# A change to a kernel

A Trainium2 kernel in Tile for eight cores. Each change is traced through the code before it is run; then its result is given, and at the end why.

## The inputs

From the reference program:

~~~python
kernel_name = 'mk_prb_d2_jaxref_r4_605626'
~~~

The reference program's inputs, by name, type and shape, before any split over the cores:

~~~text
L0_attn_x: bfloat16 [2, 2048, 256]
L0_attn_Wq: bfloat16 [256, 256]
L0_attn_bq: bfloat16 [256]
L0_attn_Wk: bfloat16 [256, 256]
L0_attn_bk: bfloat16 [256]
L0_attn_Wv: bfloat16 [256, 256]
L0_attn_bv: bfloat16 [256]
L0_attn_Wo: bfloat16 [256, 256]
L0_attn_bo: bfloat16 [256]
L0_ffn_router_w: bfloat16 [8, 256]
L0_ffn_w1: bfloat16 [8, 256, 512]
L0_ffn_w2: bfloat16 [8, 512, 256]
L1_attn_Wq: bfloat16 [256, 256]
L1_attn_bq: bfloat16 [256]
L1_attn_Wk: bfloat16 [256, 256]
L1_attn_bk: bfloat16 [256]
L1_attn_Wv: bfloat16 [256, 256]
L1_attn_bv: bfloat16 [256]
L1_attn_Wo: bfloat16 [256, 256]
L1_attn_bo: bfloat16 [256]
L1_ffn_Wg: bfloat16 [8, 256]
L1_ffn_W1: bfloat16 [8, 512, 256]
L1_ffn_W2: bfloat16 [8, 256, 512]
L1_ffn_W3: bfloat16 [8, 512, 256]
~~~

## The kernel

This version passes the check below. Parts that the changes do not touch are left out, as marked.

~~~python
import numpy as np
import concourse.bass as bass
import concourse.tile as tile
from concourse import mybir
from concourse.libnrt import PhysicalAddress, get_dma_mask_from_physical, logical_to_physical_core_id
from concourse.kernels.custom_comms.mesh import (
    tile_mesh_allgather_device,
    tile_mesh_alltoall_device,
)
F32, F16, BF16 = mybir.dt.float32, mybir.dt.float16, mybir.dt.bfloat16
ALU, ACT, AX = mybir.AluOpType, mybir.ActivationFunctionType, mybir.AxisListType
ALL8 = ("core_a", "core_b", "hbm")
GROUPS = [list(range(8))]
NE, NT, CAP, KSEL = 8, 4, 64, 512
CAP0 = 56
ROUNDS = 7
EPS = 1e-5
def input_shard_spec():
    return {
        "L0_attn_x": ("core_a", ("core_b", "hbm"), None),
        "L1_ffn_W1": (ALL8, None, None),
        "L1_ffn_W2": (ALL8, None, None),
        "L1_ffn_W3": (ALL8, None, None),
    }
def _consts():
# ... lines 26 to 33 left out
    step = np.tile(np.repeat(r, 9), (128, 1))
# ... lines 35 to 43 left out
    ).astype(np.float32)
    return c32, percore
def kernel(tc, ins, outs):
    nc = tc.nc
# ... lines 48 to 53 left out
    with ExitStack() as st:
        pool = lambda name, bufs, **k: st.enter_context(tc.tile_pool(name=name, bufs=bufs, **k))
# ... lines 56 to 58 left out
        rot = pool("rot", 3)
        sm = pool("sm", 2)
        psA = pool("psA", 2, space=bass.MemoryType.PSUM)
        psR = pool("psR", 2, space=bass.MemoryType.PSUM)
        psB = pool("psB", 2, space=bass.MemoryType.PSUM)
        psC = pool("psC", 2, space=bass.MemoryType.PSUM)
        def T(p, shape, dt, name, **k):
            return p.tile(shape, dt, name=name, **k)
        def after(inst, prev):
            tc.add_manual_dep(inst.ins, prev.ins.name, mybir.DependencyInfo(mybir.DependencyClass.NoSync, mybir.DependencyReason.DATA))
            return inst
        def preload(func, prev=None):
            inst = s.preload_act_table(func)
            if prev is not None:
                after(inst, prev)
            return inst
        rsh = lambda a, p=128: a.rearrange("(k p) n -> p k n", p=p)
        x = T(act, [128, NT, 256], BF16, "x")
# ... lines 77 to 98 left out
        def load_expert(e):
            sy.dma_start(out=w1s[:, e], in_=rsh(ins["L0_ffn_w1"][e]))
            sy.dma_start(out=w2s[:, e], in_=rsh(ins["L0_ffn_w2"][e]))
# ... lines 102 to 117 left out
        sy.dma_start(out=wo[:, 1], in_=rsh(ins["L1_attn_Wo"][:, :]))
        wqkv1 = T(wts, [128, 2, 768], BF16, "wqkv1")
        for j, n in enumerate(["Wq", "Wk", "Wv"]):
            sy.dma_start(out=wqkv1[:, :, j * 256 : j * 256 + 256], in_=rsh(ins["L1_attn_" + n][:, :]))
        b1r = T(wts, [6, 128], BF16, "b1r")
        for j, n in enumerate(["bq", "bk", "bv"]):
# ... lines 124 to 126 left out
        onest = T(cst, [128, 128], F16, "onest")
        identt = T(cst, [128, 128], F16, "identt")
        trit = T(cst, [128, 128], F16, "trit")
        onesft = T(cst, [128, 128], F32, "onesft")
        identft = T(cst, [128, 128], F32, "identft")
        iott = T(cst, [128, CAP], F16, "iott")
        def diag(o, i, op=ALU.is_equal):
            g.affine_select(out=o[:], in_=i[:], pattern=[[1, 128]], compare_op=op, fill=0.0, base=0, channel_multiplier=-1)
# ... lines 135 to 138 left out
        g.memset(onest[:], 1.0)
        diag(identt, onest)
        diag(trit, onest, ALU.is_gt)
        g.iota(iott[:], pattern=[[1, CAP]], base=0, channel_multiplier=0, allow_small_or_imprecise_dtypes=True)
# ... lines 143 to 145 left out
        def late_constants():
            g.memset(epsg[:], EPS)
            g.memset(onesft[:], 1.0)
            diag(identft, onesft)
            g.memset(z512[:], 1.0 / 512)
            g.memset(phalf[:], 0.5)
            g.tensor_copy(out=hotc[:], in_=hot9)
        hotc = T(cst, [128, 9], F16, "hotc")
        ident, tri, ones, iota, identf, onesf = identt[:], trit[:], onest[:], iott[:], identft[:], onesft[:]
        def ln_stats(src):
            stats = T(sm, [128, 6], F32, "stats", bufs=4)
            v.bn_stats(out=stats[:], in_=src)
            return stats
        def ln_aggr(mv, i, stats):
            v.bn_aggr(out=mv[:, i, :], in_=stats[:])
        def ln_root(mv, rstd, i0, n):
            rs = rstd[:, i0 : i0 + n]
            v.tensor_scalar(out=rs, in0=mv[:, i0 : i0 + n, 1], scalar1=EPS, scalar2=None, op0=ALU.add)
            g.tensor_tensor(out=rs, in0=rs, in1=nhalf[:, 0:n], op=ALU.pow)
        def ln_bias(mv, rstd, i, n=1):
            nb = T(sm, [128, n], F32, "nb")
            v.scalar_tensor_tensor(out=nb[:], in0=mv[:, i : i + n, 0], scalar=-1.0, in1=rstd[:, i : i + n], op0=ALU.mult, op1=ALU.mult)
            return nb
        def ln_act(src, dst, nb, rstd, i, j=0):
            s.activation(out=dst[:, i, :], in_=src, func=ACT.Identity, scale=rstd[:, i : i + 1], bias=nb[:, j : j + 1])
        def ln_apply(src, dst, mv, rstd, i, eng):
            eng.tensor_scalar(out=dst[:, i, :], in0=src, scalar1=mv[:, i, 0:1], scalar2=rstd[:, i : i + 1], op0=ALU.subtract, op1=ALU.mult)
        def warm(n, b=False):
            pw = T((psC, psB)[b], [128, 4, 128], F32, "pw", tag="cb"[b])
            for _ in range(n):
                t.matmul(pw[:], lhsT=onesb[:], rhs=onesb[:].unsqueeze(1).to_broadcast([128, 4, 128]), start=True, stop=True)
        def transpose_pair(dst, src, i0, idn, dt, eng):
            pp = T(psC, [128, 2, 256], dt, "pp", tag="c")
            for ii in range(2):
                for k in range(2):
                    t.transpose(pp[:, k, ii * 128 : ii * 128 + 128], src[:, i0 + ii, k * 128 : k * 128 + 128], idn)
            return eng(dst[:, :, i0 * 128 : i0 * 128 + 256], pp[:])
        vcopy = lambda o, i: v.tensor_copy(out=o, in_=i)
        scopy = lambda o, i: s.copy(out=o, in_=i)
# ... lines 185 to 210 left out
        def new_slots(cap):
            P = T(act, [128, NT, 8, cap], F16, "P%d" % cap, tag="P")
            Pw = T(act, [128, NT, 8, CAP], F16, "Pw")
            PT = T(act, [128, NT, 4, 128], F16, "PT")
            return P, Pw, PT
        def positions(mk, windowed, meanwhile=lambda: None):
            pp = T(psC, [128, NT, 8], F32, "ppos", tag="c")
            t.matmul(f2(pp[:]), lhsT=tri, rhs=f2(mk[:]), start=True, stop=not windowed)
            if windowed:
                t.matmul(pp[:, 1::2, :], lhsT=ones, rhs=mk[:, 0::2, :], start=False, stop=True)
            pos = T(act, [128, NT, 8], F16, "pos")
            pos0 = T(sm, [128, NT, 8], F32, "pos0")
            v.tensor_scalar(out=pos0[:], in0=mk[:], scalar1=-1.0, scalar2=1024.0, op0=ALU.add, op1=ALU.mult)
            meanwhile()
            v.tensor_tensor(out=pos[:], in0=pp[:], in1=pos0[:], op=ALU.add)
            return pos
        def onehot(P, pos, i0, n, eng):
            cap = P.shape[3]
            eng.tensor_tensor(out=P[:, i0 : i0 + n], in0=iota[:, 0:cap].unsqueeze(1).unsqueeze(1).to_broadcast([128, n, 8, cap]), in1=pos[:, i0 : i0 + n].unsqueeze(3).to_broadcast([128, n, 8, cap]), op=ALU.is_equal)
        def weighted(Pw, P, w, i0, n, eng):
            cap = P.shape[3]
            eng.tensor_tensor(out=Pw[:, i0 : i0 + n, :, 0:cap], in0=P[:, i0 : i0 + n], in1=w[:, i0 : i0 + n].unsqueeze(3).to_broadcast([128, n, 8, cap]), op=ALU.mult)
        def slots_t(PT, Pw, i0):
            pt_ = T(psC, [128, 2, 4, 128], F16, "ppt1", tag="c")
            for ii in range(2):
                for q in range(4):
                    t.transpose(pt_[:, ii, q, :], Pw[:, i0 + ii, 2 * q : 2 * q + 2, :].rearrange("p e c -> p (e c)"), ident)
            scopy(PT[:, i0 : i0 + 2], pt_[:])
        ov = T(act, [128, 2, NT, 8], F32, "ov")
        ovi = T(cst, [1, 2], mybir.dt.int32, "ovi")
        def overflow(layer, pos):
            cnt = T(sm, [128, 1], F16, "cnt")
            v.tensor_scalar(out=ov[:, layer], in0=pos[:], scalar1=float((CAP0, CAP)[layer]), scalar2=0.0, op0=ALU.is_ge, op1=ALU.add, accum_out=cnt[:])
            def total():
                pn = T(psC, [1, 1], F32, "pn", tag="c")
                t.matmul(pn[:], lhsT=cnt[:], rhs=onest[:, 0:1], start=True, stop=True)
                return lambda: v.tensor_copy(out=ovi[:, layer : layer + 1], in_=pn[:])
            return total
        def overflowed(layer):
            return nc.values_load(ovi[:, layer : layer + 1], min_val=0, max_val=128 * NT * 8)
        def dense(layer, up, down):
            with tc.For_i(0, NE, 1) as e:
                hd = T((act, wts)[layer], [128, 4, 512], F16, "hd%d" % layer, tag=("ssb", "w1s")[layer])
                for m in range(4):
                    up(bass.ds(e, 1), m, hd[:, m, :])
                for i in range(NT):
                    pd = T(psC, [128, 256], F32, "pd", tag="c")
                    for m in range(4):
                        t.matmul(pd[:], lhsT=hd[:, m, i * 128 : i * 128 + 128], rhs=down(bass.ds(e, 1), m), start=(m == 0), stop=(m == 3))
                    yd = T(rot, [128, 256], F32, "yd", tag="r")
                    v.tensor_scalar(out=yd[:], in0=pd[:], scalar1=ov[:, layer, i, bass.ds(e, 1)], scalar2=None, op0=ALU.mult)
                    t.matmul(res(i), lhsT=identf, rhs=yd[:], start=False, stop=True, skip_group_check=True)
        def rope(i):
            qk4 = qkv[:, i, 0:512].rearrange("p (h j) -> p h j", j=16)[:, :, 0:4].rearrange("p h (a b) -> p h a b", b=2)
            re, im = qk4[:, :, :, 0], qk4[:, :, :, 1]
            co = pc[:, 2 * i : 2 * i + 2].unsqueeze(1).to_broadcast([128, 32, 2])
            si = pc[:, 8 + 2 * i : 10 + 2 * i].unsqueeze(1).to_broadcast([128, 32, 2])
            a1, a2 = (T(sm, [128, 32, 2], F32, n) for n in ("ra1", "ra2"))
            b1, b2 = (T(sm, [128, 32, 2], F32, n) for n in ("rb1", "rb2"))
            g.tensor_tensor(out=a1[:], in0=re, in1=co, op=ALU.mult)
            g.tensor_tensor(out=a2[:], in0=im, in1=si, op=ALU.mult)
# ... lines 272 to 278 left out
        def centre(j, eng):
            pcw = T((psA, psR)[j % 2], [128, 2, 256], F32, "pcw", tag="ar"[j % 2])
            for o in range(2):
                for k in range(2):
                    t.matmul(pcw[:, o, :], lhsT=(cdiag if o == k else coff)[:], rhs=wqkv[:, k, j * 256 : j * 256 + 256], start=(k == 0), stop=(k == 1))
            eng(wc[:, :, j * 256 : j * 256 + 256], pcw[:])
        def project0(i, po_, c0, c1):
            for k in range(2):
                t.matmul(po_, lhsT=xT[:, k, i * 128 : i * 128 + 128], rhs=wc[:, k, c0:c1], start=(k == 0), stop=(k == 1))
        def project0_out(i, po_, c0, c1):
            s.activation(out=qkv[:, i, c0:c1], in_=po_, func=ACT.Copy, scale=rstd0[:, i : i + 1])
        def project0_bias(i, po_, c0, c1):
            v.scalar_tensor_tensor(out=qkv[:, i, c0:c1], in0=po_, scalar=rstd0[:, i : i + 1], in1=bqkv[:, c0:c1], op0=ALU.mult, op1=ALU.add)
        def router_logits(meanwhile):
            lgp = T(psC, [128, NT + 1, 8], F32, "lgp", tag="c")
            for k in range(2):
                t.matmul(lgp[:, NT, :], lhsT=onesb[:], rhs=wrg[:, k, 0:8], start=(k == 0), stop=(k == 1))
# ... lines 296 to 299 left out
            top = T(act, [128, NT, 8], F32, "top")
            wsums = T(sm, [128, 8], F32, "wsums")
            mws = T(sm, [128, NT, 8], F32, "mws")
            v.tensor_copy(out=wsums[:], in_=lgp[:, NT, :])
            v.tensor_tensor(out=mws[:], in0=wsums[:].unsqueeze(1).to_broadcast([128, NT, 8]), in1=mv0[:, :, 0:1].to_broadcast([128, NT, 8]), op=ALU.mult)
            v.tensor_tensor(out=lg[:], in0=lgp[:, 0:NT, :], in1=mws[:], op=ALU.subtract)
            meanwhile()
            for i in range(NT):
                v.max(out=top[:, i, :], in_=lg[:, i, :])
            v.tensor_tensor(out=mk0[:], in0=lg[:], in1=top[:, :, 1:2].to_broadcast([128, NT, 8]), op=ALU.is_ge)
            return lg, top
        def router_exp(lg, top):
            g.tensor_tensor(out=lg[:], in0=lg[:], in1=top[:, :, 0:1].to_broadcast([128, NT, 8]), op=ALU.subtract)
            g.tensor_tensor(out=lg[:], in0=lg[:], in1=rstd0[:].unsqueeze(2).to_broadcast([128, NT, 8]), op=ALU.mult)
            s.activation(out=lg[:], in_=lg[:], func=ACT.Exp)
        def router_weights(lg):
            v.tensor_tensor(out=lg[:], in0=lg[:], in1=mk0[:], op=ALU.mult)
            den = T(sm, [128, NT], F32, "den")
            v.reduce_sum(out=den[:], in_=lg[:], axis=AX.X)
            v.reciprocal(out=den[:], in_=den[:])
            v.tensor_scalar(out=den[:], in0=den[:], scalar1=64.0, scalar2=None, op0=ALU.mult)
            v.tensor_tensor(out=wr[:], in0=lg[:], in1=den[:].unsqueeze(2).to_broadcast([128, NT, 8]), op=ALU.mult)
        def kv_product():
            kvp = T(psC, [128, 2, 128], F32, "kvp", tag="c")
            for h in range(2):
                for i in range(NT):
                    t.matmul(kvp[:, h, :], lhsT=qkv[:, i, 512 + h * 128 : 640 + h * 128], rhs=qkv[:, i, 256 + h * 128 : 384 + h * 128], start=(i == 0), stop=(i == NT - 1))
            kvm = T(sm, [128, 2, 8, 16], F32, "kvm")
            for h in range(2):
                v.tensor_tensor(out=kvm[:, h], in0=kvp[:, h, :].rearrange("p (b j) -> p b j", j=16), in1=blk.unsqueeze(2).to_broadcast([128, 8, 16]), op=ALU.mult)
            kvc = T(act, [128, 2, 16], F32, "kvc")
            v.reduce_sum(out=kvc[:], in_=kvm[:].rearrange("p h b j -> p h j b"), axis=AX.X)
            tile_mesh_allgather_device(tc, kva[:], kvc[:].rearrange("p h j -> p (h j)"), "R p f -> S p R f", replica_groups=GROUPS)
        def own_expert(j):
            pp = T(psB, [128, 1024], BF16, "ppw", tag="b")
            if j < 2:
                for k in range(2):
                    for a in range(4):
                        t.transpose(pp[:, k * 512 + a * 128 : k * 512 + a * 128 + 128], n13[:, j, a, k * 128 : k * 128 + 128], identb[:])
            else:
                for k in range(4):
                    for a in range(2):
                        t.transpose(pp[:, k * 256 + a * 128 : k * 256 + a * 128 + 128], n2[:, a, k * 128 : k * 128 + 128], identb[:])
            return lambda: s.copy(out=mine[:, j, :], in_=pp[:])
        def share_up():
            tile_mesh_allgather_device(tc, share13[:].rearrange("p r j f -> p r (j f)"), mine[:, 0:2].rearrange("p j f -> p (j f)"), "R p f -> S p R f", replica_groups=GROUPS, stream="w")
        def share_down():
            tile_mesh_allgather_device(tc, share2[:], mine[:, 2], "R p f -> S p R f", replica_groups=GROUPS, stream="v")
        bvt = T(cst, [128, 2], BF16, "bvt")
        sq = T(sm, [128, 2, 8], F32, "sq")
        nw = T(sm, [128, 1], F32, "nw")
        def layer1_biases():
            ptb = T(psC, [128, 6], BF16, "ptb", tag="c")
            t.transpose(ptb[:], b1r[:], identb[:6, :6])
            v.tensor_copy(out=bqk1[:], in_=ptb[:, 0:4])
            v.tensor_copy(out=bvt[:], in_=ptb[:, 4:6])
        def gate_weights():
            g.tensor_tensor(out=sq[:], in0=wrg[:, :, 8:16], in1=wrg[:, :, 8:16], op=ALU.mult)
            g.memset(wgrep[:], 0.0)
            for k in range(2):
                for hv in range(2):
                    g.tensor_copy(out=wgrep[:, k, hv, :, :, hv], in_=wrg[:, k, 8:16].unsqueeze(2).to_broadcast([128, 8, 8]))
        def layer1_bo():
            pbo = T(psC, [128, 256], F32, "pbo", tag="c")
            for h in range(2):
                t.matmul(pbo[:], lhsT=bvt[:, h : h + 1].to_broadcast([128, 128]), rhs=wo[:, 1, h, :], start=(h == 0), stop=(h == 1))
            v.tensor_tensor(out=bo1[:], in0=pbo[:], in1=bo2[:, 1, :], op=ALU.add)
        def layer1_bound():
            pnw = T(psC, [128, 8], F32, "pnw", tag="c")
            for k in range(2):
                t.matmul(pnw[:], lhsT=onesf, rhs=sq[:, k, :], start=(k == 0), stop=(k == 1))
            nw8 = T(sm, [128, 8], F32, "nw8")
            v.scalar_tensor_tensor(out=nw8[:], in0=pnw[:], scalar=16.2 * 16.2, in1=pc[:, 24:32], op0=ALU.mult, op1=ALU.mult, accum_out=nw[:])
            g.tensor_tensor(out=nw[:], in0=nw[:], in1=phalf[:], op=ALU.pow)
        def search_grid():
            v.tensor_scalar(out=steps[:].rearrange("p r q -> p (r q)"), in0=stepc, scalar1=nw[:, 0:1], scalar2=None, op0=ALU.mult)
            v.tensor_scalar(out=doffr[:], in0=doff, scalar1=nw[:, 0:1], scalar2=None, op0=ALU.mult)
            v.tensor_scalar(out=th[:, 0:1], in0=offs[:, 0:1], scalar1=-1.0, scalar2=nw[:, 0:1], op0=ALU.add, op1=ALU.mult)
        kvbd = T(sm, [128, 2, 8, 16], BF16, "kvbd")
        kvs = T(sm, [128, 2, 16], F32, "kvs")
        def kv_sum():
            g.tensor_tensor(out=kva[:], in0=kva[:], in1=pc[:, 16:24].unsqueeze(2).to_broadcast([128, 8, 32]), op=ALU.mult)
            v.reduce_sum(out=kvs[:], in_=kva[:].rearrange("p r (h j) -> p h j r", h=2), axis=AX.X)
        def kv_matrix():
            for h in range(2):
                g.tensor_tensor(out=kvbd[:, h], in0=kvs[:, h, :].unsqueeze(1).to_broadcast([128, 8, 16]), in1=blk.unsqueeze(2).to_broadcast([128, 8, 16]), op=ALU.mult)
        def kv_out():
            pm = T(psC, [128, 2, 256], F32, "pm", tag="c")
            for h in range(2):
                t.matmul(pm[:, h, :], lhsT=kvbd[:, h].rearrange("p b j -> p (b j)"), rhs=wo[:, 0, h, :], start=True, stop=True)
            s.activation(out=mm[:], in_=pm[:], func=ACT.Copy, scale=0.25)
        def gather0(i, eng):
            for k in range(2):
                pg = T((psA, psR)[k], [128, 8, CAP0], F32, "pg", tag="ar"[k])
                t.matmul(pg[:].rearrange("p e c -> p (e c)"), lhsT=xn[:, i, k * 128 : k * 128 + 128], rhs=P0[:, i].rearrange("p e c -> p (e c)"), start=True, stop=True)
                eng[k](xg0[:, k, :, i, :], pg[:])
        def up0(e):
            h0 = h0s[e % 4]
            for m2 in range(2):
                ph = T((psA, psR)[m2], [128, 2, NT * CAP0], F32, "ph", tag="ar"[m2])
                for mi in range(2):
                    m = m2 * 2 + mi
                    for k in range(2):
                        t.matmul(ph[:, mi, :], lhsT=w1s[:, e, k, m * 128 : m * 128 + 128], rhs=xg0[:, k, e].rearrange("p i c -> p (i c)"), start=(k == 0), stop=(k == 1))
                r = T(rot, [128, 2 * NT * CAP0], F16, "r")
                s.activation(out=r[:], in_=ph[:].rearrange("p m n -> p (m n)"), func=ACT.Relu, scale=0.125)
                v.tensor_tensor(out=h0[:, m2 * 2 * NT * CAP0 : (m2 * 2 + 2) * NT * CAP0], in0=r[:], in1=r[:], op=ALU.mult)
            return h0
        def down0(q, hs, evac=(scopy, vcopy)):
            for i2 in range(2):
                py = T(psB, [128, 2, 256], F32, "py", tag="b")
                for ii in range(2):
                    i = i2 * 2 + ii
                    for m in range(4):
                        for ee in range(2):
                            last = t.matmul(py[ee * 64 : ee * 64 + 64, ii, :], lhsT=hs[ee][:, (m * NT + i) * CAP0 : (m * NT + i) * CAP0 + 64], rhs=w2s[:, 2 * q + ee, m, :], start=(m == 0), stop=(m == 3))
                evac[i2](ysc0[:, q, i2 * 2 : i2 * 2 + 2, :], py[:])
            return last
        ET = mybir.EngineType
        ordered = {ET.PE, ET.DVE, ET.Activation, ET.Pool}
        with tc.manual_schedule(engines=ordered):
# ... lines 421 to 448 left out
            pos = positions(mk0, False, lambda: ln_apply(x[:, 2, :], xn, mv0, rstd0, 2, v))
            pv = [T(psA, [128, 2, 256], F32, "pv", tag="a")]
            for i in range(2):
                project0(i, pv[0][:, i, :], 512, 768)
            for i in range(2, 4):
                pq[i] = T(psC, [128, 512], F32, "pq", tag="c")
                project0(i, pq[i][:], 0, 512)
            pv.append(T(psB, [128, 2, 256], F32, "pv", tag="b"))
            for i in range(2):
                project0(2 + i, pv[1][:, i, :], 512, 768)
            def project0_done(i):
                (project0_bias if i else project0_out)(i, pq[i][:], 0, 512)
                if i == 0:
                    project0_out(0, pv[0][:, 0, :], 512, 768)
                    g.tensor_tensor(out=qkv[:, i, :], in0=qkv[:, i, :], in1=bqkv[:], op=ALU.add)
                rope(i)
# ... lines 465 to 469 left out
            project0_done(0)
            project0_out(1, pv[0][:, 1, :], 512, 768)
            g.tensor_tensor(out=qkv[:, 1, 512:768], in0=qkv[:, 1, 512:768], in1=bqkv[:, 512:768], op=ALU.add)
            for i in range(NT):
# ... lines 474 to 480 left out
            for i in range(2, 4):
                project0_bias(i, pv[1][:, i - 2, :], 512, 768)
            hs = [up0(0)]
            hs.append(up0(1))
# ... lines 485 to 503 left out
            weighted(Pw0, P0, wr, 2, 2, g)
            slots_t(PT0, Pw0, 0)
            nxt.append(up0(5))
            hs = nxt
            kv_matrix()
            gate_weights()
            for i0 in (0, 2):
                transpose_pair(qT, qkv, i0, ident, F16, (scopy, vcopy)[i0 // 2])
            nxt = [up0(6)]
            layer1_biases()
            slots_t(PT0, Pw0, 2)
            layer1_bo()
            down0(2, hs)
            layer1_bound()
            search_grid()
            kv_out()
            many = overflowed(0)
            nxt.append(up0(7))
            preload(ACT.Sqrt, s.copy(out=epsc[:], in_=epsg[:]))
            resb = [T(psR, [128, 2, 256], F32, "res%d" % j, tag="r") for j in range(2)]
            res = lambda i: resb[i // 2][:, i % 2, :]
            for j in range(2):
                t.matmul(resb[j][:], lhsT=identb[:], rhs=x[:, 2 * j : 2 * j + 2, :], start=True, stop=True)
                t.matmul(resb[j][:], lhsT=onesb[0:1, :], rhs=bo2[0:1, 0, :].unsqueeze(1).to_broadcast([1, 2, 256]), start=False, stop=True, skip_group_check=True)
            for i in range(NT):
                for h in range(2):
                    t.matmul(res(i), lhsT=qT[:, h, i * 128 : i * 128 + 128], rhs=mm[:, h, :], start=False, stop=True, skip_group_check=True)
                for q in range(3):
                    t.matmul(res(i), lhsT=PT0[:, i, q, :], rhs=ysc0[:, q, i, :], start=False, stop=True, skip_group_check=True)
            with tc.If(many > 0):
                for i in (0, 2):
                    transpose_pair(xnT, xn, i, ident, F16, vcopy)
                def up(e, m, hd):
                    pu = T(psB, [128, 512], F32, "pu", tag="b")
                    for k in range(2):
                        t.matmul(pu[:], lhsT=w1s[:, e, k, m * 128 : m * 128 + 128].squeeze(1), rhs=xnT[:, k, :], start=(k == 0), stop=(k == 1))
                    r = T(rot, [128, 512], F16, "rd", tag="r")
                    rf = r[:]
                    s.activation(out=rf, in_=pu[:], func=ACT.Relu, scale=0.125)
                    v.tensor_tensor(out=hd, in0=rf, in1=rf, op=ALU.mult)
                dense(0, up, lambda e, m: w2s[:, e, m, :].squeeze(1))
            down0(3, nxt, (scopy, scopy))
            for i in range(NT):
                t.matmul(res(i), lhsT=PT0[:, i, 3, :], rhs=ysc0[:, 3, i, :], start=False, stop=True, skip_group_check=True)
            own = own_expert(2)
            warm(4)
        xn1 = T(act, [128, NT, 256], F16, "xn1", tag="xn1")
        x1T = T(act, [128, 2, 512], F16, "x1T", tag="xT")
        mv1 = T(act, [128, NT, 2], F32, "mv1")
        rstd1 = T(act, [128, NT], F32, "rstd1")
        sct = T(act, [128, NT, 8], F32, "sct")
        scs = T(act, [128, 256], F32, "scs")
        sce = T(act, [128, 256], F32, "sce")
        q1T = T(act, [128, 2, 512], F16, "q1T")
        k1T = T(act, [128, 2, 512], F16, "k1T")
        v1 = T(act, [128, NT, 8, 33], F16, "v1")
        prob = T(wts, [128, 4, NT, 2, 64], F16, "prob", tag="w2s")
        PTp = T(act, [128, 4, NT, 2, 64], F16, "PTp", tag="qkv")
        nmx = T(act, [128, 4, NT, 2], F32, "nmx")
        ssb = T(act, [128, 4, NT, 2, 64], F32, "ssb")
        sc8 = 32.0 ** -0.5
        psl = {}
        def project(j, h, on_act):
            pq = T((psA, psB)[h], [128, 512], F32, "pq1", tag="ab"[h])
            for k in range(2):
                t.matmul(pq[:], lhsT=wqkv1[:, k, j * 256 + h * 128 : j * 256 + h * 128 + 128], rhs=x1T[:, k, :], start=(k == 0), stop=(k == 1))
            dst, bias = (q1T, k1T)[j], bqk1[:, j * 2 + h : j * 2 + h + 1]
            if on_act:
                s.activation(out=dst[:, h, :], in_=pq[:], func=ACT.Identity, bias=bias)
            else:
                v.tensor_scalar(out=dst[:, h, :], in0=pq[:], scalar1=bias, scalar2=None, op0=ALU.add)
        def project_v(i2):
            pv = T(psB, [128, 2, 256], F32, "pv1", tag="b")
            for ii in range(2):
                i = i2 * 2 + ii
                for k in range(2):
                    t.matmul(pv[:, ii, :], lhsT=x1T[:, k, i * 128 : i * 128 + 128], rhs=wqkv1[:, k, 512:768], start=(k == 0), stop=(k == 1))
            scopy(v1[:, i2 * 2 : i2 * 2 + 2, :, 0:32], pv[:].rearrange("p i (h d) -> p i h d", d=32))
        def scores(rg):
            ps = psl[rg] = T((psA, psB)[rg // 2], [128, NT, 2, 64], F32, "ps", tag="ab"[rg // 2])
            for i in range(NT):
                for hh in range(2):
                    for b in range(2):
                        tok = slice(i * 128 + b * 64, i * 128 + b * 64 + 64)
                        t.matmul(ps[b * 64 : b * 64 + 64, i, hh, :], lhsT=q1T[rg * 32 : rg * 32 + 32, hh, tok], rhs=k1T[rg * 32 : rg * 32 + 32, hh, tok], start=True, stop=True)
        def row_max(rg, half, later=False):
            ii = slice(half * 2, half * 2 + 2)
            v.tensor_reduce(out=nmx[:, rg, ii], in_=ssb[:, rg, ii], axis=AX.X, op=ALU.max)
            sub = lambda: g.tensor_tensor(out=ssb[:, rg, ii], in0=ssb[:, rg, ii], in1=nmx[:, rg, ii].unsqueeze(3).to_broadcast([128, 2, 2, 64]), op=ALU.subtract)
            return sub if later else sub()
        def exps(rg):
            return s.activation(out=prob[:, rg], in_=ssb[:, rg], func=ACT.Exp, scale=sc8)
        def prob_t(rg):
            ppt = T(psA, [128, NT, 2, 64], F16, "ppt", tag="a")
            for i in range(NT):
                for hh in range(2):
                    for b in range(2):
                        pr = slice(b * 64, b * 64 + 64)
                        t.transpose(ppt[pr, i, hh, :], prob[pr, rg, i, hh, :], identt[pr, pr])
            return lambda eng: eng(PTp[:, rg], ppt[:])
        nmax = T(sm, [128, 1], F32, "nmax")
        rsum = T(sm, [128, 1], F32, "rsum")
        ex = T(act, [128, 256], F32, "ex")
        junk = T(act, [128, 256], F32, "junk")
        thr = T(act, [128, 8, 1], F32, "thr")
        tm = T(act, [128, 8, 1], F32, "tm")
        tz = T(act, [128, 8, 1], F32, "tz")
        oN = T(act, [128, NT, 256], F16, "oN")
        aT = T(act, [128, 2, 512], F16, "aT")
        mx2 = T(sm, [1, 1], F32, "mx2")
        mm2 = T(sm, [128, 1], F32, "mm2")
        z1 = T(sm, [128, 1], F32, "z1")
        def count(rd):
            c1 = T(sm, [128, 1], F16, "c1")
            v.tensor_scalar(out=junk[:], in0=sce[:], scalar1=th[:, rd : rd + 1], scalar2=32.0, op0=ALU.is_ge, op1=ALU.add, accum_out=c1[:])
            pcnt = T(psC, [128, 9], F32, "pcnt", tag="c")
            t.matmul(pcnt[:], lhsT=c1[:].to_broadcast([128, 128]), rhs=hotc[:], start=True, stop=True)
            v.tensor_tensor(out=steps[:, rd, 8:9], in0=th[:, rd : rd + 1], in1=doffr[:, rd : rd + 1], op=ALU.add)
            return pcnt
        def narrow(rd, pcnt):
            j9 = T(sm, [128, 9], F32, "j9")
            v.scalar_tensor_tensor(out=j9[:], in0=pcnt[:], scalar=float(KSEL + 512), in1=steps[:, rd, :], op0=ALU.is_ge, op1=ALU.mult, accum_out=th[:, rd + 1 : rd + 2])
        def attn_heads(i):
            po = T(psC, [128, 8, 33], F32, "po", tag="c")
            for hh in range(2):
                for rg in range(4):
                    h = hh * 4 + rg
                    for b in range(2):
                        pr = slice(b * 64, b * 64 + 64)
                        t.matmul(po[pr, h, :], lhsT=PTp[pr, rg, i, hh, :], rhs=v1[pr, i, h, :], start=True, stop=True)
            def finish():
                rz = T(sm, [128, 8], F32, "rz")
                v.reciprocal(out=rz[:], in_=po[:, :, 32])
                v.tensor_tensor(out=oN[:, i, :].rearrange("p (h d) -> p h d", d=32), in0=po[:, :, 0:32], in1=rz[:].unsqueeze(2).to_broadcast([128, 8, 32]), op=ALU.mult)
            return finish
        def attn_out(i):
            for h in range(2):
                t.matmul(res(i), lhsT=aT[:, h, i * 128 : i * 128 + 128], rhs=wo[:, 1, h, :], start=False, stop=True, skip_group_check=True)
        bc = lambda a: a[:, :, 0].unsqueeze(1).to_broadcast([128, NT, 8])
        mk = T(act, [128, NT, 8], F16, "mk")
        wt = T(act, [128, NT, 8], F32, "wt")
        xg = T(act, [128, 2, 2, 8, CAP], F16, "xg1", tag="xg")
        ysc = T(act, [128, 2, 4, 256], F16, "ysc1", tag="ysc")
        fin = T(act, [128, NT, 256], BF16, "fin")
        def gather(w, h, evac, bank="ab"):
            pgs = [T({"a": psA, "b": psB, "c": psC}[bank[k]], [128, 4 * CAP], F32, "pg", tag=bank[k]) for k in range(2)]
            for i in (2 * w, 2 * w + 1):
                for k in range(2):
                    t.matmul(pgs[k][:], lhsT=xn1[:, i, k * 128 : k * 128 + 128], rhs=P[:, i, 4 * h : 4 * h + 4].rearrange("p e c -> p (e c)"), start=(i == 2 * w), stop=(i == 2 * w + 1))
            for k in range(2):
                evac[k](xg[:, w, k, 4 * h : 4 * h + 4].rearrange("p e c -> p (e c)"), pgs[k][:])
        def pair_up(w, q):
            pab = []
            for j in range(2):
                pa = T((psA, psB)[j], [128, 2, 4, CAP], F32, "pf%d" % j, tag="ab"[j])
                for ee in range(2):
                    e = 2 * q + ee
                    for m in range(4):
                        for k in range(2):
                            t.matmul(pa[:, ee, m, :], lhsT=share13[:, e, j, k * 512 + m * 128 : k * 512 + m * 128 + 128], rhs=xg[:, w, k, e, :], start=(k == 0), stop=(k == 1))
                pab.append(pa)
            sl = T(rot, [128, 2, 4, CAP], F32, "sl", bufs=2)
            s.activation(out=sl[:], in_=pab[0][:], func=ACT.Silu)
            h1 = T(rot, [128, 2, 4, CAP], F16, "h1")
            v.scalar_tensor_tensor(out=h1[:], in0=sl[:], scalar=1.0 / 64, in1=pab[1][:], op0=ALU.mult, op1=ALU.mult)
            return h1
        def pair_down(w, q, h1):
            py = T(psC, [128, 256], F32, "py1", tag="c")
            for k in range(4):
                for ee in range(2):
                    t.matmul(py[ee * 64 : ee * 64 + 64, :], lhsT=h1[:, ee, k, :], rhs=share2[:, 2 * q + ee, k * 256 : k * 256 + 256], start=(k == 0), stop=(k == 3))
            scopy(ysc[:, w, q, :], py[:])
        def scatter(i, q):
            t.matmul(res(i), lhsT=PT[:, i, q, :], rhs=ysc[:, i // 2, q, :], start=False, stop=True, skip_group_check=True)
        with tc.manual_schedule(engines=ordered):
            def store(i):
                v.tensor_tensor(out=fin[:, i, :], in0=res(i), in1=bo1[:], op=ALU.add)
            psr = T(psC, [128, 256], F32, "psr", tag="c")
            def gate(hv):
                for k in range(2):
                    t.matmul(psr[:], lhsT=wgrep[:, k, hv].rearrange("p e g h -> p (e g h)"), rhs=x1T[:, k, hv * 256 : hv * 256 + 256], start=(hv + k == 0), stop=(hv + k == 2))
            def root(i0):
                rs = rstd1[:, i0 : i0 + 2]
                s.activation(out=rs, in_=mv1[:, i0 : i0 + 2, 1], func=ACT.Sqrt, bias=epsc[:])
                return lambda: v.reciprocal(out=rs, in_=rs)
            st = [ln_stats(res(i)) for i in (0, 1)]
            for i in (0, 1):
                ln_aggr(mv1, i, st[i])
            recip = root(0)
            st.append(ln_stats(res(2)))
            recip()
            nb = ln_bias(mv1, rstd1, 0, 2)
            ln_act(res(0), xn1, nb, rstd1, 0, 0)
            st.append(ln_stats(res(3)))
            for i in (2, 3):
                ln_aggr(mv1, i, st[i])
            recip = root(2)
            recip()
            ln_act(res(1), xn1, nb, rstd1, 1, 1)
            preload(ACT.Exp, transpose_pair(x1T, xn1, 0, ident, F16, scopy))
            own()
            for i in (2, 3):
                ln_apply(res(i), xn1, mv1, rstd1, i, v)
            warm(2, True)
            transpose_pair(x1T, xn1, 2, ident, F16, vcopy)
            gate(0)
            warm(1, True)
            gate(1)
            v.tensor_copy(out=scs[:], in_=psr[:])
            tile_mesh_alltoall_device(tc, sce[:], scs[:], "R (S q) t -> S (R q) t", {"q": 16}, replica_groups=GROUPS)
            project(1, 0, False)
            project(0, 0, True)
            g.memset(v1[:, :, :, 32:33], 1.0)
            project(0, 1, True)
            project(1, 1, True)
            def collect(rg):
                scores(rg)
                scopy(ssb[:, rg], psl[rg][:])
            evac = {}
            for rd in range(ROUNDS):
                rounds = count(rd)
                if rd == 0:
                    pst = T(psC, [128, NT, 8], F32, "pst", tag="c")
                    for i in range(NT):
                        for k in range(2):
                            t.matmul(pst[:, i, :], lhsT=x1T[:, k, i * 128 : i * 128 + 128], rhs=wrg[:, k, 8:16], start=(k == 0), stop=(k == 1))
                    scopy(sct[:], pst[:])
                    v.tensor_reduce(out=mm2[:], in_=sce[:], axis=AX.X, op=ALU.max)
                    project_v(0)
                if rd == 1:
                    pmx = T(psC, [1, 128], F32, "pmx", tag="c")
                    t.transpose(pmx[:], mm2[:], identf)
                    collect(0)
                    collect(1)
                if rd == 2:
# ... lines 739 to 741 left out
                    collect(3)
                    pbc = T(psC, [128, 1], F32, "pbc", tag="c")
                    t.matmul(pbc[:], lhsT=onesf[0:1, :], rhs=mx2[:], start=True, stop=True)
                if rd == 3:
                    row_max(0, 1)
                    s.activation(out=nmax[:], in_=pbc[:], func=ACT.Copy, scale=-1.0)
                    s.activation(out=ex[:], in_=sce[:], func=ACT.Exp, bias=nmax[:])
                    tile_mesh_allgather_device(tc, tm[:], nmax[:], "R p f -> S p R f", replica_groups=GROUPS, stream="t")
                    exps(0)
                    warm(1)
                if rd == 4:
                    row_max(1, 0)
                    project_v(1)
                if rd == 5:
                    row_max(1, 1)
                    exps(1)
                    evac[0] = prob_t(0)
                    evac[0](scopy)
                    warm(1, True)
                if rd == 6:
                    sub = row_max(2, 0, True)
                narrow(rd, rounds)
            lo = th[:, ROUNDS : ROUNDS + 1]
            tile_mesh_allgather_device(tc, thr[:], lo, "R p f -> S p R f", replica_groups=GROUPS)
            share_down()
            sub()
            v.scalar_tensor_tensor(out=junk[:], in0=sce[:], scalar=lo, in1=ex[:], op0=ALU.is_ge, op1=ALU.mult, accum_out=z1[:])
            row_max(2, 1)
            row_max(3, 0)
            warm(3, True)
            pz = T(psC, [128, 1], F32, "pz", tag="c")
            t.matmul(pz[:], lhsT=z512[:], rhs=z1[:], start=True, stop=True)
            warm(1, True)
            exps(2)
            v.tensor_tensor(out=mk[:], in0=sct[:], in1=thr[:, :, 0].unsqueeze(1).to_broadcast([128, NT, 8]), op=ALU.is_ge)
            pos = positions(mk, True, lambda: v.reciprocal(out=rsum[:], in_=pz[:]))
            prob_t(1)(scopy)
            warm(1, True)
            g.tensor_tensor(out=wt[:], in0=sct[:], in1=bc(tm), op=ALU.add)
            g.tensor_scalar(out=wt[:], in0=wt[:], scalar1=0.0, scalar2=None, op0=ALU.min)
            total = overflow(1, pos)
            flag = total()
            P, Pw, PT = new_slots(CAP)
            half = lambda i, h: v.tensor_tensor(out=P[:, i, 4 * h : 4 * h + 4], in0=iota.unsqueeze(1).to_broadcast([128, 4, CAP]), in1=pos[:, i, 4 * h : 4 * h + 4].unsqueeze(2).to_broadcast([128, 4, CAP]), op=ALU.is_equal)
            half(0, 0)
            half(1, 0)
            flag()
            row_max(3, 1)
            wexp = s.activation(out=wt[:], in_=wt[:], func=ACT.Exp)
            preload(ACT.Silu, exps(3))
            half(0, 1)
            half(1, 1)
            gather(0, 0, (vcopy, vcopy))
            gather(0, 1, (vcopy, vcopy), "cc")
            warm(3, True)
            tile_mesh_allgather_device(tc, tz[:], rsum[:], "R p f -> S p R f", replica_groups=GROUPS, stream="u")
            g.tensor_tensor(out=wt[:], in0=wt[:], in1=bc(tz), op=ALU.mult)
            many = overflowed(1)
            weighted(Pw, P, wt, 0, 2, g)
            with tc.If(many > 0):
                g.tensor_tensor(out=ov[:, 1], in0=ov[:, 1], in1=wt[:], op=ALU.mult)
                def up(e, m, hd):
                    pu = []
                    for j in range(2):
                        pu.append(T((psA, psB)[j], [128, 512], F32, "pu%d" % j, tag="ab"[j]))
                        for k in range(2):
                            t.matmul(pu[j][:], lhsT=share13[:, e, j, k * 512 + m * 128 : k * 512 + m * 128 + 128].squeeze(1), rhs=x1T[:, k, :], start=(k == 0), stop=(k == 1))
                    sl = T(rot, [128, 2, 4, CAP], F32, "sl", bufs=2)
                    sf = sl[:].rearrange("p a b c -> p (a b c)")
                    s.activation(out=sf, in_=pu[0][:], func=ACT.Silu)
                    v.scalar_tensor_tensor(out=hd, in0=sf, scalar=1.0 / 64, in1=pu[1][:], op0=ALU.mult, op1=ALU.mult)
                dense(1, up, lambda e, m: share2[:, e, m * 256 : m * 256 + 256].squeeze(1))
            every = T(wts, [128, 8, NT, 256], BF16, "every", tag="w1s")
            onehot(P, pos, 2, 2, v)
            h1 = pair_up(0, 0)
            weighted(Pw, P, wt, 2, 2, g)
            work = [(w, q) for w in range(2) for q in range(4)]
            for n, (w, q) in enumerate(work):
                if n in (1, 2, 3, 5):
                    i = min(n - 1, 3)
                    attn_heads(i)()
                if n in (4, 6):
                    slots_t(PT, Pw, n - 4)
                nxt = pair_up(*work[n + 1]) if n + 1 < len(work) else None
                if n == 0:
                    prob_t(2)(scopy)
                    prob_t(3)(vcopy)
                if n == 1:
                    gather(1, 0, (scopy, vcopy))
                    gather(1, 1, (scopy, vcopy))
                if n in (3, 6):
                    transpose_pair(aT, oN, (n - 3) // 3 * 2, ident, F16, scopy)
                if n in (4, 7):
                    for i in ((0, 1), (2, 3))[n // 7]:
                        attn_out(i)
                if n == 5:
                    for i in (0, 1):
                        for k in range(4):
                            scatter(i, k)
                    for i in (0, 1):
                        store(i)
                pair_down(w, q, h1)
                if n == 7:
                    for i in (2, 3):
                        for k in range(3):
                            scatter(i, k)
                h1 = nxt
            for i in (2, 3):
                scatter(i, 3)
            for i in (2, 3):
                store(i)
        ov = out.rearrange("b (c i p) d -> p (b c) i d", p=128, i=NT)
        eng = [mybir.EngineType.Pool, mybir.EngineType.SP]
        pieces = [(0, 2), (2, 3), (3, 4)]
        with tc.collective(replica_groups=GROUPS, shared_outs=[every[:]], sems=len(pieces)) as cc:
            for arm in tc.SwitchCoreId(eng, n=256):
                rank = arm.logical % 8
                ph8 = [logical_to_physical_core_id(arm.logical - rank + r, arm.node_id_4, trn_type="TRN2") for r in range(8)]
                masks = [get_dma_mask_from_physical(src_phys=ph8[r], dst_phys=ph8[0]) for r in range(8)]
                if rank:
                    pa_ = PhysicalAddress.from_phys(ph8[0])
                    for j, (a, c) in enumerate(pieces):
                        cc.remote_dma(every[:, rank, a:c, :], fin[:, a:c, :], remote_sem=cc.sems[j], dma_engine_mask=masks[rank], pid=pa_.pnc, routing_id=pa_.rid)
                else:
                    cc.wait_entry_barrier(synchronizes=[every[:]])
                    total = sum(bin(m).count("1") for m in masks[1:])
                    for j, (a, c) in enumerate(pieces):
                        cc.wait_inc(cc.sems[j], total, acquire=[every[:, :, a:c, :]])
                    for j, (a, c) in enumerate(pieces):
                        sy.dma_start(out=ov[:, 0, a:c], in_=fin[:, a:c, :])
                        for i in range(a, c):
                            sy.dma_start(out=ov[:, 1:8, i], in_=every[:, 1:8, i])
~~~

## The check

Each version is built for the chip and then run in the instruction-level simulator with its race detector on. The run must end, and the outputs must be finite and agree with the reference within bounds. A version can fail by a data race, a semaphore race, a deadlock, NaN or inf, wrong values, a read of memory that it has not written, or a refusal by the build. The simulator fills memory that was never written with NaN and refuses most reads of bytes that still belong to an earlier tile. Tile gives a tile its slot at its first write; tiles of one tag take their slots in the order in which the code first writes them, while other ready work may be reordered; a deadlock over slots is found when the kernel is built.

## Change 1, to the kernel above

~~~diff
--- before.py
+++ after.py
@@ -576,8 +576,11 @@
             pv = T(psB, [128, 2, 256], F32, "pv1", tag="b")
             for ii in range(2):
                 i = i2 * 2 + ii
-                for k in range(2):
-                    t.matmul(pv[:, ii, :], lhsT=x1T[:, k, i * 128 : i * 128 + 128], rhs=wqkv1[:, k, 512:768], start=(k == 0), stop=(k == 1))
+                for b in range(2):
+                    tok = slice(i * 128 + b * 64, i * 128 + b * 64 + 64)
+                    for k in range(2):
+                        for hh in range(2):
+                            t.matmul(pv[hh * 64 : hh * 64 + 64, ii, b * 128 : b * 128 + 128], lhsT=x1T[:, k, tok], rhs=wqkv1[:, k, 512 + hh * 128 : 640 + hh * 128], start=(k == 0), stop=(k == 1))
             scopy(v1[:, i2 * 2 : i2 * 2 + 2, :, 0:32], pv[:].rearrange("p i (h d) -> p i h d", d=32))
         def scores(rg):
             ps = psl[rg] = T((psA, psB)[rg // 2], [128, NT, 2, 64], F32, "ps", tag="ab"[rg // 2])
@@ -596,10 +599,7 @@
         def prob_t(rg):
             ppt = T(psA, [128, NT, 2, 64], F16, "ppt", tag="a")
             for i in range(NT):
-                for hh in range(2):
-                    for b in range(2):
-                        pr = slice(b * 64, b * 64 + 64)
-                        t.transpose(ppt[pr, i, hh, :], prob[pr, rg, i, hh, :], identt[pr, pr])
+                t.transpose(ppt[:, i].rearrange("p b q -> p (b q)"), prob[:, rg, i].rearrange("p h k -> p (h k)"), ident[:])
             return lambda eng: eng(PTp[:, rg], ppt[:])
         nmax = T(sm, [128, 1], F32, "nmax")
         rsum = T(sm, [128, 1], F32, "rsum")
@@ -629,8 +629,8 @@
                 for rg in range(4):
                     h = hh * 4 + rg
                     for b in range(2):
-                        pr = slice(b * 64, b * 64 + 64)
-                        t.matmul(po[pr, h, :], lhsT=PTp[pr, rg, i, hh, :], rhs=v1[pr, i, h, :], start=True, stop=True)
+                        pr = slice(hh * 64, hh * 64 + 64)
+                        t.matmul(po[b * 64 : b * 64 + 64, h, :], lhsT=PTp[pr, rg, i, b, :], rhs=v1[pr, i, b * 4 + rg, :], start=True, stop=True)
             def finish():
                 rz = T(sm, [128, 8], F32, "rz")
                 v.reciprocal(out=rz[:], in_=po[:, :, 32])
~~~

### Trace

1. Hunks in order.
   - `project_v`: the `psB` tile `pv` (tag "b") is now filled by 64-partition matmuls over b, k and hh. The copy into `v1` is unchanged.
   - `prob_t`: four 64×64 transposes per i become one 128×128 transpose into `ppt` (`psA`, tag "a"). `PTp` changes layout.
   - `attn_heads`: the operand partitions become `hh * 64`, the output partitions `b * 64`, the PTp index `b`, and the v1 index `b * 4 + rg`. The target is `po` (`psC`, tag "c").
   - No semaphore, tag, tile size or allocation order changes.

2. `project_v`, meaning. With ii=0, b=0, hh=0, `lhsT=x1T[:, k, tok]` holds 64 tokens and `rhs` holds columns 512..640, which are V heads 0 to 3. The output is partitions 0..63, columns 0..128. For hh=1 the rhs is 640..768, heads 4 to 7, on partitions 64..127, same columns. For b=1 the tokens are 64..127 of the block and the columns 128..256. After `rearrange("p i (h d) -> p i h d", d=32)`, `v1[hh*64+key, i, b*4+rg, d]` is V of token i*128+b*64+key for head hh*4+rg. Every partition and column of `pv` is written: 2 halves × 2 ii × 2 b × 128 columns.

3. Does `start=(k == 0)` destroy an open sum in `pv`? The tile is 2·256·4 = 2048 bytes, one bank. The order for one (ii, b) is k0/hh0, k0/hh1, k1/hh0, k1/hh1. By the Trainium skill's PSUM page, a starting matmul clears written bits over the whole bank, but only in the 32-partition quadrants it writes. k0/hh1 clears quadrants 2 and 3, so hh0's bits in quadrants 0 and 1 survive until k1/hh0 adds. The next b starts only after both k=1 matmuls are issued. Clearing leaves the data of finished columns alone, so the sums hold on the first trip, on ii=0/b=1 and on the last.

4. Operand rules here: K is 128, M is 64, N is 128, and the output starts at partition 0 or 64, both legal column tiles. All use the full row extent, so no two row tiles meet in `pv`. The ones column `v1[:, :, :, 32:33]` is set by `g.memset` over all partitions and all eight head indices, so the re-indexing still finds 1.0 there.

5. `prob_t`. `prob[:, rg, i]` is [128, 2, 64] with partitions (b q) and free (hh key), contiguous, flattened to 128 columns. The transpose gives partition hh*64+key and free b*64+q, written as `ppt[:, i]` flattened (b q). F16 in, F16 out, unit step and even length, so the paired 2-byte words are aligned. `ident` is `identt[:]`, a 128×128 F16 view made by `diag(identt, onest)`; the extra `[:]` keeps its shape. All of `ppt` is covered over i=0..3, so `eng(PTp[:, rg], ppt[:])` reads no unwritten byte.

6. Do producer and consumer agree? `PTp[pr, rg, i, b, :]` with `pr` at hh*64 is keys by queries of block b, head hh*4+rg. `v1[pr, i, b * 4 + rg, :]` is that block's V for the same head, keys on the same partitions. The product lands at `po[b*64+q, h, :]` with h = hh*4+rg. That is what `finish` divides by `po[:, :, 32]` and writes to `oN`. The arithmetic closes; wrong indexing is excluded.

7. Does `attn_heads` still keep its PE tiles apart? `po` is 8·33·4 = 1056 bytes, one bank. Every matmul has K=64 and M=64. The row tile follows the operands' start partition, the column tile the output's.
   - Removed lines: row start b*64 and column start b*64, so pairs (0,0) and (64,64). Each row tile had its own quadrants.
   - Added lines: row start hh*64 and column start b*64. For hh=0, rg=0: (0,0), (0,64). For hh=0, rg=3: (0,0), (0,64). For hh=1, rg=0: (64,0), (64,64). Last trip, hh=1, rg=3: (64,0), (64,64).
   Row tiles 0 and 64 therefore both write quadrants 0 and 1 of the same bank, and also both write quadrants 2 and 3.

8. Does anything order them? The boundary is between the hh=0, rg=3 matmuls, columns 99..131 of `po`, and the hh=1, rg=0 matmuls, columns 132..164. The bytes are disjoint, so there is no byte overlap to wait on, and both are on one engine. The Trainium skill's TensorE page says matmuls on distinct row groups run concurrently, starting about 4 ns apart, although they start and complete in program order. The (0,0) matmul of rg=3 precedes (64,0) of the next head by only one other matmul, itself at (0,64). N=33 keeps each streaming longer than those starts are apart.

9. Is that overlap permitted? The PSUM page says different row tiles may not access one bank at the same time, that software must synchronise them, and that two such writes into one bank × quadrant were measured to raise the collision error, or wrong sums at very small widths. Tile orders two TensorE instructions on one tile by queue order alone, which is stated to be enough except across row tiles. No copy, wait or other tile stands between the hh=0 and hh=1 halves. By contrast `scores` keeps one row tile, `rg * 32`, per `ps` bank. The suspicion stands, on each of the four i of `attn_heads`.

10. Remaining places. The full-array `prob_t` transposes use one row extent. The matmuls around `attn_heads` in the `work` loop, such as `pair_up` and `pair_down`, write other tiles, and two live tiles cannot share a bank. `po` still takes one "c" slot and is released by `finish()`, so slot order is as before. `PTp` consumers are only `attn_heads`, as printed. `_consts`, `rope` and `router_logits` are partly left out and bear on none of this.

11. Weighing. Layout, accumulation, shapes and slots all come out consistent, so finite wrong values, NaN and a build refusal have no support in the lines. One fault remains: two row tiles of the 64×64 mode write the same quadrants of `po`'s bank with queue order only. The forecast is a PSUM bank conflict reported as a race at the hh=0 to hh=1 step. The doubt is whether the detector treats disjoint columns of one bank × quadrant as conflicting when both writers sit on the TensorE queue.

Verdict before the run: it fails with a data race (chance of passing: 36 in 100).

### Result

The version failed with a data race.

~~~text
concourse.bass_interp.WorkerRaceCondition: Worker process crashed during simulation: 1 (exit code 1), 5 (exit code 1), 6 (exit code 1), 7 (exit code 1)
Worker 1 raised bass_rust.PsumBankConflict: PSUM bank conflict (core 0): PE WRITE(po_1585) and the earlier PE WRITE(po_1585) both use PSUM bank 6, partitions 0-31, and nothing orders them: the earlier instruction is PE instruction #1199 and engine PE is only synchronized with PE instructions through #1169. PSUM collision: two Tensor Engine matmuls from different row tiles (stationary operands at SBUF partitions 0 and 64, tiling mode 64x64) write the same PSUM bank quadrant (partitions 0-63 and 0-63) without ordering. The PE array runs different row tiles of one tiling mode concurrently; on trn [cut]
Prior Instruction I-1592 :  PE Matmult out=[dt.float32@po_1585_set+99:[[264, 64], [1, 33]]] in=[dt.float16@v1_997_set+99:[[1056, 64], [1, 33]], dt.float16@PTp_999_set+1536:[[2048, 64], [1, 64]]] start_tensor_calc=True stop_tensor_calc=True tile_size=(64, 64) tile_position=(0, 0) ldweights=False  layer=timed_kernel
Current Instruction I-1594 :  PE Matmult out=[dt.float32@po_1585_set+132:[[264, 64], [1, 33]]] in=[dt.float16@v1_997_set+67584:[[1056, 64], [1, 33]], dt.float16@PTp_999_set+131072:[[2048, 64], [1, 64]]] start_tensor_calc=True stop_tensor_calc=True tile_size=(64, 64) tile_position=(64, 0) ldweights=False  layer=timed_kernel
Prior Instruction Traceback:
File "kernel.py", line 822, in kernel
attn_heads(i)()
File "kernel.py", line 633, in attn_heads
t.matmul(po[b * 64 : b * 64 + 64, h, :], lhsT=PTp[pr, rg, i, b, :], rhs=v1[pr, i, b * 4 + rg, :], start=True, stop=True)
~~~

## Trying a fix

Steps 7 to 9 found this. The prior instruction I-1592 is column 99, hh=0, rg=3, position (0, 0); the current I-1594 is column 132, hh=1, rg=0, position (64, 0). Both write bank 6, partitions 0-31. Each hh needs its own bank.

~~~diff
--- before.py
+++ after.py
@@ -625,5 +625,5 @@
             v.scalar_tensor_tensor(out=j9[:], in0=pcnt[:], scalar=float(KSEL + 512), in1=steps[:, rd, :], op0=ALU.is_ge, op1=ALU.mult, accum_out=th[:, rd + 1 : rd + 2])
         def attn_heads(i):
-            po = T(psC, [128, 8, 33], F32, "po", tag="c")
+            po = [T(psC, [128, 4, 33], F32, "po", tag="c") for _ in range(2)]
             for hh in range(2):
                 for rg in range(4):
@@ -631,9 +631,11 @@
                     for b in range(2):
                         pr = slice(hh * 64, hh * 64 + 64)
-                        t.matmul(po[b * 64 : b * 64 + 64, h, :], lhsT=PTp[pr, rg, i, b, :], rhs=v1[pr, i, b * 4 + rg, :], start=True, stop=True)
+                        t.matmul(po[hh][b * 64 : b * 64 + 64, rg, :], lhsT=PTp[pr, rg, i, b, :], rhs=v1[pr, i, b * 4 + rg, :], start=True, stop=True)
             def finish():
                 rz = T(sm, [128, 8], F32, "rz")
-                v.reciprocal(out=rz[:], in_=po[:, :, 32])
-                v.tensor_tensor(out=oN[:, i, :].rearrange("p (h d) -> p h d", d=32), in0=po[:, :, 0:32], in1=rz[:].unsqueeze(2).to_broadcast([128, 8, 32]), op=ALU.mult)
+                for hh in range(2):
+                    rh = rz[:, hh * 4 : hh * 4 + 4]
+                    v.reciprocal(out=rh, in_=po[hh][:, :, 32])
+                    v.tensor_tensor(out=oN[:, i, hh * 128 : hh * 128 + 128].rearrange("p (h d) -> p h d", d=32), in0=po[hh][:, :, 0:32], in1=rh.unsqueeze(2).to_broadcast([128, 4, 32]), op=ALU.mult)
             return finish
         def attn_out(i):
~~~

Each `po` bank now receives one row tile only, and the two live tiles cannot share a bank. Both `psC` slots are taken at once, but each printed tag "c" tile used before `attn_heads` in the loop is already evacuated, and `finish` follows directly, so no slot deadlock is expected. The pool keeps its 2 banks. The remaining risk is a wrong value in the new layout that the race hid; steps 2 and 6 hold against it. Chance of passing: 88 in 100.

The patched version passed the check.

The pass confirms the cause and the patch cures it: the two row tiles no longer meet in one bank, and the values agree with the reference, though the patched version was not run on a chip. "Each hh needs its own bank" is too strong: positions (0, 0) and (64, 64) may share one, as before the change. Given up is one free `psC` slot, since each `attn_heads` call now takes both.

## Why change 1 failed

The deciding rule is on the Trainium skill's PSUM page: matmuls of different row tiles may not write one bank and quadrant at the same time, a different address there is no protection, and software must order them. Tile leaves two TensorE writes to one bank of one tile, with no copy or wait between them, in queue order only, which does not do that across row tiles. Before the change, operands and output shared `pr`, so the two row tiles wrote separate quadrants of `po`. A chip is at risk too: that page measured error 1004 for such writes at 4 or more columns, and these have 33.

The trace in hindsight. Steps 7 to 9 decided it, and they hold in what they say of tile positions, of the pair and of the row-tile rule. The timing at the end of step 8 is not tested: the detector reports the missing order, not a measured overlap, and the TensorE page also gives a floor of about 25 ns between matmul starts. The result settles the doubt left in step 11: the detector does count disjoint columns of one bank quadrant, both written by PE from different row tiles of one tiling mode without ordering, as a conflict. The layout findings of steps 2, 5 and 6 fit the pass of the patched version, which keeps that `project_v`, that `prob_t` and the same operand indexing; the failing version's own values were not run to the end. No deciding step rested on left-out lines.

To carry over. When a change to matmuls with 64 or fewer contraction rows lets the operands' start partition and the output's start partition vary independently, list the (row, column) tile positions for each PSUM tile and check that no two row tiles write the same bank and quadrant without a wait, even at disjoint columns.
